# A change to a kernel

A Trainium2 kernel in raw Bass. Each change is traced through the code before it is run; then its result is given, and at the end why.

## The inputs

From the reference program:

~~~python
kernel_name = 'mk_lm_tower_d1_tok_ids512_r4_c87c1f'
~~~

The reference program's inputs, by name, type and shape:

~~~text
x: int32 [2, 2048]
L0_tok_W: float32 [128, 50257]
L0_tok_b: float32 [128]
L0_attn_w_qkv: float32 [128, 384]
L0_attn_w_out: float32 [128, 128]
L0_attn_b_out: float32 [128]
L0_attn_norm_g: float32 [1, 8, 1, 1]
L0_attn_norm_b: float32 [1, 8, 1, 1]
L0_ffn_ln_g: float32 [128]
L0_ffn_ln_b: float32 [128]
L0_ffn_Wq: float32 [128, 128]
L0_ffn_Wk: float32 [128, 128]
L0_ffn_Wv: float32 [128, 128]
L0_ffn_Wo: float32 [128, 128]
L0_ffn_qn_g: float32 [64]
L0_ffn_kn_g: float32 [64]
L0_ffn_gate_W: float32 [128, 8]
L0_ffn_gate_b: float32 [8]
L0_ffn_W1: float32 [8, 128, 512]
L0_ffn_b1: float32 [8, 512]
L0_ffn_W2: float32 [8, 512, 128]
L0_ffn_b2: float32 [8, 128]
~~~

## The kernel

This version passes the check below. Parts that the changes do not touch are left out, as marked.

~~~python
from contextlib import ExitStack
import numpy as np
import concourse.bass as bass
from concourse import mybir
F32 = mybir.dt.float32
F16 = mybir.dt.float16
I32 = mybir.dt.int32
ALU = mybir.AluOpType
ACT = mybir.ActivationFunctionType
AX = mybir.AxisListType.X
P = 128
B, N, D = 2, 2048, 128
NT = N // P
T = B * NT
HA, DA = 8, 16
HS, DS = 2, 64
E, FF = 8, 512
FT = FF // P
NQ = N // 512
CH = 512
# ... lines 21 to 24 left out
WS = 64.0
VW = 2 * DS + 1
XW = 2 * DA + 2
C_ID, C_U, C_L, C_LAST, C_ROW, C_HEAD, C_INV, C_POS = 0, 128, 256, 384, 512, 516, 524, 540
C_END = C_POS + NT * D
R_TB, R_BO, R_GB, R_NG, R_NB = 0, 128, 256, 264, 272
R_END = 280
K_LG, K_LB, K_QG, K_KG, K_B1 = 0, 1, 2, 3, 4
K_END = K_B1 + E * FT
def tower(nc, ids, emb_rows, consts, consts16, rows, cols, w_qkv, w_out, w_sm, w_o, w_gate, w12_rows, b2, out):
    with ExitStack() as ctx:
        def sb(name, shape, dt=F32):
            return ctx.enter_context(nc.sbuf_tensor(name, shape, dt))
# ... lines 38 to 41 left out
        row = sb("row", [P, R_END])
        col = sb("col", [P, K_END])
        idx = sb("idx", [P, T], I32)
        wqkv = sb("wqkv", [P, 3, D])
        wout = sb("wout", [P, D])
# ... lines 47 to 53 stand in the diff
        ln_eps, l2_eps = eps[:, 0:2], eps[:, 2:10]
        credit = sb("credit", [P, 16])
        h_all = sb("h_all", [P, T, D])
        kh = sb("kh", [P, B * N], F16)
        kl = sb("kl", [P, B * N], F16)
        qh = sb("qh", [P, B * N], F16)
        ql = sb("ql", [P, B * N], F16)
        v16 = sb("v16", [P, T, HS, VW], F16)
        y2 = sb("y2", [P, B * N])
        yhi = y2[:, 0:B * N // 2].bitcast(F16)
        ylo = y2[:, B * N // 2:].bitcast(F16)
        arena = sb("arena", [P, 2 * E * FF])
        w12 = arena[:].bitcast(F16).rearrange("p (w z d) -> p w z d", z=2, d=D)
        ident = cst[:, C_ID:C_ID + P]
        upper = cst[:, C_U:C_U + P]
# ... lines 69 to 74 left out
        neg_qk = [c16[:, (4 + z) * P:(5 + z) * P] for z in range(2)]
# ... lines 76 to 78 left out
        def early(*dims):
            n = int(np.prod(dims))
            piece = room[:, taken[0]:taken[0] + n]
            taken[0] += n
            assert taken[0] <= 8448
# ... lines 84 to 116 left out
        qk2 = sb("qk2", [P, B, 4 * DS])
        ss = sb("ss", [P, 2, 3, B * 4])
        qkn = sb("qkn", [P, B, 4 * DS])
        mx = sb("mx", [P, 2, 4, NQ, HS])
        mpad = sb("mpad", [P, 4, HS, DS], F16)
        later = [0]
        def late(n, dt=F32):
            piece = room[:, later[0]:later[0] + n]
            later[0] += n
            assert later[0] <= 8448
            return piece.bitcast(F16) if dt == F16 else piece
        p32 = late(QR * CH).rearrange("p (i t) -> p i t", t=CH)
        phi = late(PR * CH // 2, F16).rearrange("p (i t) -> p i t", t=CH)
        plo = late(PR * CH // 2, F16).rearrange("p (i t) -> p i t", t=CH)
        oT, y32 = late(CH), late(CH)
        qm = late(CH, F16).rearrange("p (i t) -> p i t", t=CH)
        rl = sb("rl", [P, HS, 4])
# ... lines 134 to 140 stand in the diff
        hid = cst[:, C_POS:C_POS + 4 * CH].rearrange("p (u t) -> p u t", u=4)
        hhi = sqf[:, 0:2 * CH].bitcast(F16).rearrange("p (u t) -> p u t", u=4)
        hlo = sqf[:, 2 * CH:4 * CH].bitcast(F16).rearrange("p (u t) -> p u t", u=4)
        gs = sb("gs", [P, B * NQ, 4, E])
        ps = ctx.enter_context(nc.psum_tensor("ps", [P, 8, 512], F32))
        names = """load_c load_a load_w load_s load_stage load_stage1 whigh_ready wlow_ready setup stats veps
# ... lines 147 to 149 left out
            st2_link agg2 rr_ready x2_ready x2T_ps hxT_sb qkv2_ps sqqk ss_ready rn_ready qkn_ready
            vhi_ready vlo_ready qkd_ps hi_ready lo_ready sm_ps sm_used max_link mneg mrow_ps mrow_sb s_ps
            s_used p_ready plo_pool plo_dve pv_done o_link o_used oT_ps oT_sb y_ps yhi_ready ylo_ready
            lg_ps lg_link lg_ready eg_ready gate_ready gT_ps gT_sb b2_ps h2_ready hid_ps hid_ready hhi_ready
            hlo_even hlo_odd l2_link x_sb v_link ao_link w2_done eo_used stored"""
        S = {name: sem(name) for name in names.split()}
        GATHERED = [sem(f"gathered{c}") for c in range(NT)]
        NPIECE = 2 * E * FF // 512
# ... lines 158 to 165 left out
        LAST = B * NQ - 1
        NEXP = B * NQ * E
# ... lines 168 to 171 left out
        def _(sp):
            sp.dma_start(idx[:], ids).then_inc(S["load_c"], 16)
            sp.dma_start(row[:], rows).then_inc(S["load_a"], 16)
# ... lines 175 to 182 left out
            sp.dma_start(wgate[:], w_gate).then_inc(S["load_s"], 16)
            sp.dma_start(b2s[:], b2).then_inc(S["load_s"], 16)
# ... lines 185 to 190 left out
            for m in range(B * NQ):
                c, b = m // B, m % B
                sp.wait_ge(S["eo_used"], (m + 1) * E * 4 + 8)
                for r in range(4):
                    t = b * N + c * CH + r * P
# ... lines 196 to 198 left out
        def _(pool):
# ... lines 200 to 212 left out
            def front(c, par):
                pool.wait_ge(S["stats"], c + 1)
                g.tensor_tensor(rs[par][:], mv[par][:, :, 1], ln_eps, ALU.add).then_inc(S["veps"], 1)
                pool.wait_ge(S["veps"], c + 1)
                g.tensor_tensor(rs[par][:], rs[par][:], mhalf[:, 0:B], ALU.pow).then_inc(S["rstd"], 1)
            def out_bias(c):
                pool.wait_ge(S["xn_ready"], c + 1)
                g.tensor_tensor(h_all[:, ds(2 * c, 2), :], h_all[:, ds(2 * c, 2), :],
                                row[:, R_BO:R_BO + D].unsqueeze(1).to_broadcast([P, B, D]),
                                ALU.add).then_inc(S["hb_ready"], 1)
            def state_add(c):
                for b in range(B):
                    pool.wait_ge(S["sgc_ready"], 2 * c + b + 1)
                    g.tensor_tensor(sg[:, b], sg[:, b], sgc[:, b], ALU.add).then_inc(S["sg_ready"], 1)
            def coefs(c):
# ... lines 228 to 231 left out
                g.tensor_tensor(sm[:, 5], sm[:, 4], row[:, R_NG:R_NG + HA].unsqueeze(1).to_broadcast([P, B, HA]),
# ... lines 233 to 236 left out
                g.tensor_tensor(sm[:, 7], row[:, R_NB:R_NB + HA].unsqueeze(1).to_broadcast([P, B, HA]), sm[:, 6],
                                ALU.subtract).then_inc(S["coef"], 1)
            def weights_low(n):
                piece = w12[:, 4 * n:4 * n + 4]
                pool.wait_ge(S["whigh_ready"], n + 1)
                g.tensor_tensor(piece[:, :, 1, :], scaled[n % 2].rearrange("p (w d) -> p w d", d=D),
                                piece[:, :, 0, :], ALU.subtract).then_inc(S["wlow_ready"], 1)
# ... lines 244 to 253 left out
            g.memset(v16[:, :, :, DS:DS + 1], 1.0).then_inc(S["setup"], 1)
# ... lines 255 to 281 left out
            def l2_factors(c):
                par = c % 2
                pool.wait_ge(S["ss_ready"], c + 1)
                g.tensor_tensor(ss[:, par, 1], ss[:, par, 0], l2_eps, ALU.add).then_inc(S["l2_link"], 1)
# ... lines 286 to 308 left out
            def low_y(m):
                pool.wait_ge(S["yhi_ready"], m + 1)
                g.tensor_tensor(ylo[:, m * CH:(m + 1) * CH], y32, yhi[:, m * CH:(m + 1) * CH],
                                ALU.subtract).then_inc(S["ylo_ready"], 1)
# ... lines 313 to 328 left out
        def _(act):
# ... lines 330 to 368 left out
            def weights_high(n):
                act.wait_ge(S[STAGED[n % 2]], 16 * (n // 2 + 1))
                a.activation(w12[:, 4 * n:4 * n + 4, 0, :], stage[n % 2].rearrange("p (w d) -> p w d", d=D),
                             ACT.Copy, scale=WS)
                a.activation(scaled[n % 2], stage[n % 2], ACT.Copy, scale=WS).then_inc(S["whigh_ready"], 1)
# ... lines 374 to 413 left out
            def normed_T(c):
                act.wait_ge(S["x2T_ps"], c + 1)
                a.activation(hxT[c % 2].rearrange("p b t -> p (b t)"), ps[:, x2_bank(c), 0:B * P],
                             ACT.Identity, bias=col[:, K_LB:K_LB + 1], scale=col[:, K_LG:K_LG + 1]
                             ).then_inc(S["hxT_sb"], 1)
            def squares(c):
# ... lines 420 to 426 left out
                a.copy(v16[:, 2 * c:2 * c + B, :, 0:DS],
                       ps[:, q:q + B, 2 * D:3 * D].rearrange("p b (h d) -> p b h d", h=HS)).then_inc(S["vhi_ready"], 1)
            def high_qk(c):
                act.wait_ge(S["qkd_ps"], c + 1)
                bank = t_bank(c)
                a.activation(chunk(qh, c), ps[:, bank, 0:2 * P].rearrange("p (b t) -> p b t", b=B),
                             ACT.Copy, scale=qkg8[:])
                a.activation(chunk(kh, c), ps[:, bank, 2 * P:].rearrange("p (b t) -> p b t", b=B),
                             ACT.Copy, scale=col[:, K_KG:K_KG + 1]).then_inc(S["hi_ready"], 1)
# ... lines 436 to 453 left out
            def max_row(it):
                act.wait_ge(S["mrow_ps"], it + 1)
                a.copy(qm[:, it % 2], ps[:, 5, :]).then_inc(S["mrow_sb"], 1)
            def out_part(m, j):
                if j == 1:
                    act.wait_ge(S["oT_ps"], m + 1)
                    a.copy(oT, ps[:, 5, :]).then_inc(S["oT_sb"], 1)
                if j == 2:
                    act.wait_ge(S["y_ps"], m + 1)
                    if m:
                        act.wait_ge(S["ylo_ready"], m)
                    a.copy(y32, ps[:, 5, :])
                    a.copy(yhi[:, m * CH:(m + 1) * CH], ps[:, 5, :]).then_inc(S["yhi_ready"], 1)
                if j == 3:
                    act.wait_ge(S["lg_ready"], m + 1)
# ... lines 469 to 475 stand in the diff
                    lo = STEPS[s][2] * P
                    for i in (2 * s, 2 * s + 1):
                        act.wait_ge(S["s_ps"], s + 1)
                        if i >= QR:
# ... lines 480 to 492 left out
                for m in range(LAST):
                    if s - YAT[m] in ACT_Y:
                        out_part(m, ACT_Y.index(s - YAT[m]) + 1)
            a.preload_act_table(ACT.Gelu_apprx_tanh)
            for n in range(NEXP):
                for f in range(FT):
                    k = n % E * FT + f
                    act.wait_ge(S["hid_ps"], n * FT + f + 1)
                    act.wait_ge(S["hlo_even" if f % 2 == 0 else "hlo_odd"], 2 * n + f // 2 + 1)
                    a.activation(hid[:, f], ps[:, HBANK[f], :], ACT.Gelu_apprx_tanh,
                                 bias=col[:, K_B1 + k:K_B1 + k + 1], scale=1.0 / WS).then_inc(S["hid_ready"], 1)
                    if n * FT + f in ACT_AT:
                        out_part(LAST, ACT_AT.index(n * FT + f) + 1)
        @block.vector
        def _(dve):
# ... lines 508 to 511 left out
            def token_bias(c0, c1):
                v.tensor_tensor(pos[:, c0:c1], pos[:, c0:c1], row[:, R_TB:R_TB + D].unsqueeze(1).to_broadcast([P, c1 - c0, D]),
                                ALU.add).then_inc(S["pos_ready"], 1)
# ... lines 515 to 517 left out
            def embed(c, par):
                h = h_all[:, ds(2 * c, 2), :]
                dve.wait_ge(GATHERED[c], 16 * B)
                v.tensor_tensor(h, h, cst[:, ds(C_POS + c * D, D)].unsqueeze(1).to_broadcast([P, B, D]),
                                ALU.add).then_inc(S["front_link"], 1)
# ... lines 523 to 532 left out
            def normed(c, par):
                dve.wait_ge(S["rstd"], c + 1)
                dve.wait_ge(S["stats"], c + 1)
                for b in range(B):
                    last = v.tensor_scalar(xn[par][:, b], h_all[:, ds(2 * c + b, 1), :].rearrange("p a d -> p (a d)"),
                                           mv[par][:, b, 0:1], rs[par][:, b:b + 1], ALU.subtract, ALU.mult)
                last.then_inc(S["xn_ready"], 1)
            def state_out(c, b, first=False):
# ... lines 541 to 543 left out
                v.tensor_tensor(sgc[:, b].rearrange("p (h w) -> p h w", w=XW),
                                ps[:, 7, 0:HA * XW].rearrange("p (h w) -> p h w", w=XW),
                                head.unsqueeze(2).to_broadcast([P, HA, XW]), ALU.mult).then_inc(S["sgc_ready"], 1)
            def h1_out(c):
# ... lines 548 to 550 left out
                v.tensor_tensor(h, ps[:, 0, B * P:].rearrange("p (b d) -> p b d", b=B), h, ALU.add
# ... lines 552 to 556 left out
            v.tensor_reduce(x0[:], xnT[0], AX, ALU.add
# ... lines 558 to 562 left out
            v.tensor_scalar(qkg8[:], col[:, K_QG:K_QG + 1], float(DS) ** 0.5, None, ALU.mult).then_inc(S["pos_ready"], 1)
# ... lines 564 to 566 left out
            def link(ins):
                nonlocal links
# ... lines 569 to 571 left out
            low_h = lower.unsqueeze(1).to_broadcast([P, HA, P])
# ... lines 573 to 578 left out
            for b in range(B):
                dve.wait_ge(S["dt_sb"], b + 1)
                link(v.tensor_reduce(sm[:, 1, b], dtm[:, b], AX, ALU.add))
                link(v.tensor_scalar(sm[:, 0, b], sm[:, 1, b], inv0, None, ALU.mult))
                for h in range(HA):
                    last = v.scalar_tensor_tensor(dtm[:, b, h], dtm[:, b, h], sm[:, 0, b, h:h + 1], lower,
                                                  ALU.subtract, ALU.mult)
# ... lines 586 to 589 left out
            link(v.tensor_reduce(sm[:, 1, 1], sq[:, 1], AX, ALU.add))
            dve.wait_ge(S["sq_act"], 1)
            v.tensor_scalar(sm[:, 3], sm[:, 1], inv0, DOT_EPS, ALU.mult, ALU.add).then_inc(S["var_ready"], 1)
            for b in range(B):
                state_out(0, b, first=True)
            def outputs(c, cur, first=False):
# ... lines 596 to 602 left out
                v.tensor_tensor(ao2.rearrange("p b (h e) -> p b h e", e=DA),
                                V1[cur].rearrange("p b (h e) -> p b h e", e=DA),
                                shift.unsqueeze(3).to_broadcast([P, B, HA, DA]), ALU.mult
                                ).then_inc(S["ao_link"], 1)
                dve.wait_ge(S["ao_link"], c + 1)
                v.tensor_tensor(ao, ao, ao2, ALU.add).then_inc(S["ao_ready"], 1)
            def variances(c, cur):
# ... lines 610 to 614 left out
                v.tensor_scalar(sm[:, 0].unsqueeze(3), SUMS[cur][:, :, :, 2 * DA:2 * DA + 1], inv, None, ALU.mult
                                ).then_inc(S["core_link"], 1)
                dve.wait_ge(S["core_link"], k + 1)
                v.tensor_reduce(ab[:], prod.rearrange("p b (h e) -> p b h e", e=DA), AX, ALU.add
# ... lines 619 to 622 left out
                v.scalar_tensor_tensor(sm[:, 1], ab[:], inv, sm[:, 2], ALU.mult, ALU.subtract
                                       ).then_inc(S["v_link"], 1)
                dve.wait_ge(S["v_link"], c)
                v.tensor_scalar(sm[:, 3], sm[:, 1], 0.0, DOT_EPS, ALU.max, ALU.add).then_inc(S["var_ready"], 1)
            def masked(c, b):
                dve.wait_ge(S["dt_ps"], 2 * c + b + 1)
                dve.wait_ge(S["x_ps"], 2 * c + b - 1)
                v.tensor_tensor(dtm[:, b], ps[:, 3:5, :].rearrange("p z (h j) -> p (z h) j", j=P),
                                upper.unsqueeze(1).to_broadcast([P, HA, P]), ALU.mult).then_inc(S["dt_sb"], 1)
            def stats2(c):
# ... lines 633 to 642 left out
                v.tensor_scalar(rr[:, c, 0], mv2[:, c, :, 1], 1.0 + LN_EPS, LN_EPS * LN_EPS, ALU.mult, ALU.add
# ... lines 644 to 666 left out
            def normed2(c):
                par = c % 2
                dve.wait_ge(S["rr_ready"], c + 1)
                for b in range(B):
                    last = v.tensor_scalar(x2[par][:, b], h_all[:, 2 * c + b, :],
                                           mv2[:, c, b, 0:1], rr[:, c, 1, b:b + 1], ALU.subtract, ALU.mult)
                last.then_inc(S["x2_ready"], 1)
            def sum_squares(c):
                dve.wait_ge(S["sqqk"], c + 1)
                v.tensor_reduce(ss[:, c % 2, 0], qk2[:].rearrange("p b (g e) -> p (b g) e", e=DS), AX, ALU.add
                                ).then_inc(S["ss_ready"], 1)
            def low_v(c):
                q = QB[c % 2]
                dve.wait_ge(S["vhi_ready"], c + 1)
                v.tensor_tensor(v16[:, 2 * c:2 * c + B, :, DS + 1:],
                                ps[:, q:q + B, 2 * D:3 * D].rearrange("p b (h e) -> p b h e", h=HS),
                                v16[:, 2 * c:2 * c + B, :, 0:DS], ALU.subtract).then_inc(S["vlo_ready"], 1)
            def unit_qk(c):
# ... lines 685 to 688 left out
                v.tensor_tensor(qkn[:].rearrange("p b (g e) -> p b g e", e=DS),
                                ps[:, q:q + B, 0:4 * DS].rearrange("p b (g e) -> p b g e", e=DS),
                                ss[:, c % 2, 2].rearrange("p (b g) -> p b g", b=B).unsqueeze(3)
                                .to_broadcast([P, B, 4, DS]), ALU.mult).then_inc(S["qkn_ready"], 1)
            def low_qk(c):
                bank = t_bank(c)
                dve.wait_ge(S["hi_ready"], c + 1)
                v.scalar_tensor_tensor(chunk(ql, c), ps[:, bank, 0:2 * P].rearrange("p (b t) -> p b t", b=B),
                                       qkg8[:], chunk(qh, c), ALU.mult, ALU.subtract)
                v.scalar_tensor_tensor(chunk(kl, c), ps[:, bank, 2 * P:].rearrange("p (b t) -> p b t", b=B),
                                       col[:, K_KG:K_KG + 1], chunk(kh, c), ALU.mult, ALU.subtract
                                       ).then_inc(S["lo_ready"], 1)
# ... lines 701 to 712 left out
            sum_squares(0)
            masked(NT - 1, 1)
            low_v(0)
            stats2(NT - 3)
            outputs(NT - 2, 0)
# ... lines 718 to 729 stand in the diff
                    dve.wait_ge(S["sm_used"], k + 1)
                    if it:
                        dve.wait_ge(S["mrow_ps"], it)
                    v.tensor_reduce(mpad[:, :, :, 0], mx[:, it % 2, :, 0:c + 1].rearrange("p r k h -> p r h k"), AX, ALU.max
                                    ).then_inc(S["mneg"], 1)
            def single_max(i):
                r, h = i // HS, i % HS
# ... lines 737 to 762 left out
            for c in range(BTAIL):
                step_b(c)
            unit_qk(NT - 2)
            low_qk(NT - 3)
            def out_part(m, j):
# ... lines 768 to 783 stand in the diff
                    dve.wait_ge(S["b2_ps"], m + 1)
                    hc = h_all[:, ds(8 * (m // 2) + m % 2, 4, step=2), :]
                    v.tensor_tensor(hc, ps[:, 5, :].rearrange("p (r d) -> p r d", r=4), hc, ALU.add
                                    ).then_inc(S["h2_ready"], 1)
            def head_out(it):
# ... lines 789 to 791 left out
                o = ps[:, 6:8, 0:4 * (DS + 1)].rearrange("p h (r e) -> p h r e", r=4)
                v.reciprocal(rl[:], o[:, :, :, DS]).then_inc(S["o_link"], 1)
                dve.wait_ge(S["o_link"], it + 1)
                v.tensor_tensor(och[:].rearrange("p r (h d) -> p h r d", h=HS), o[:, :, :, 0:DS],
                                rl[:].unsqueeze(3).to_broadcast([P, HS, 4, DS]), ALU.mult).then_inc(S["o_used"], 1)
            for s in range(NSTEP + LAG + 8):
                if s == 0:
                    unit_qk(NT - 1)
                    low_qk(NT - 2)
                for part in MSLOT.get(s, ())[:1]:
                    row_max(*part, (0, 1))
                if s == 1:
                    low_qk(NT - 1)
                for it in range(len(ITEMS)):
                    if s == OAT[it]:
                        head_out(it)
                for i in (2 * s, 2 * s + 1):
                    if s < NSTEP and not on_pool(i):
                        lo = STEPS[s][2] * P
                        dve.wait_ge(S["p_ready"], i + 1)
                        if i >= PR:
                            dve.wait_ge(S["pv_done"], i - PR + 1)
                        v.tensor_tensor(plo[:, i % PR, lo:], p32[:, i % QR, lo:], phi[:, i % PR, lo:], ALU.subtract
                                        ).then_inc(S["plo_dve"], 1)
                for part in MSLOT.get(s, ())[1:]:
                    row_max(*part, (0, 1))
                for m in range(LAST):
                    if s - YAT[m] in DVE_Y:
                        out_part(m, DVE_Y.index(s - YAT[m]) + 3)
            dve.wait_ge(S["wlow_ready"], NPIECE)
            def add_rows(n, r):
                m = n // E
                hr = h_all[:, (m // 2) * 8 + m % 2 + 2 * r, :]
                if r == 0 and n % E == 0:
                    dve.wait_ge(S["h2_ready"], m + 1)
# ... lines 827 to 830 left out
                v.scalar_tensor_tensor(hr, ps[:, EBANK[n % 2], r * D:(r + 1) * D], gs[:, m, r, n % E:n % E + 1], hr,
                                       ALU.mult, ALU.add).then_inc(S["eo_used"], 1)
            def halves(n, f):
# ... lines 834 to 841 left out
                v.tensor_tensor(hlo[:, f], hid[:, f], hhi[:, f], ALU.subtract
                                ).then_inc(S["hlo_even" if f % 2 == 0 else "hlo_odd"], 1)
            for n in range(NEXP):
                for f in range(FT):
                    halves(n, f)
                    if n * FT + f in DVE_AT:
                        out_part(LAST, DVE_AT.index(n * FT + f) + 3)
# ... lines 849 to 851 left out
        def _(pe):
            t_ = nc.tensor
            def mm(o, l, r, start=True, stop=True):
                return t_.matmul(o, l, r, start=start, stop=stop, skip_group_check=True)
            def xn_T(c, par, first=False):
# ... lines 857 to 860 left out
                for b in range(B):
                    last = t_.transpose(ps[:, 0, b * P:(b + 1) * P], xn[par][:, b], ident)
                last.then_inc(S["xnT_ps"], 1)
            def project(c, par, first=False):
# ... lines 865 to 867 left out
                mm(ps[:, 1, 0:B * P], wqkv[:, 0], xnT[par].rearrange("p b t -> p (b t)"))
                mm(ps[:, 1, B * P:], wqkv[:, 1], xsT[par].rearrange("p b t -> p (b t)")).then_inc(S["qkT_ps"], 1)
            def project_rows(c, par, b, first=False):
                if not (first and b == 0):
                    pe.wait_ge(S["qkv_sb"], 2 * c + b)
                mm(ps[:, 2, 0:D], xnT[par][:, b], wqkv[:, 0])
                mm(ps[:, 2, 2 * D:3 * D], xnT[par][:, b], wqkv[:, 2])
                mm(ps[:, 2, D:2 * D], xsT[par][:, b], wqkv[:, 1]).then_inc(S["qkv_ps"], 1)
            def out_T(c):
                pe.wait_ge(S["ao_ready"], c + 1)
                for b in range(B):
                    last = t_.transpose(ps[:, 0, (B + b) * P:(B + b + 1) * P], ao[:, b], ident)
                last.then_inc(S["aoT_ps"], 1)
            def out_project(c):
                pe.wait_ge(S["aoT_sb"], c + 1)
                for b in range(B):
                    last = mm(ps[:, 0, (B + b) * P:(B + b + 1) * P], aoT[:, b], wout[:])
                last.then_inc(S["pr_ps"], 1)
            def dots(par, b, still, moving, bank=3):
                for z in range(2):
                    half = slice(z * 64, (z + 1) * 64)
                    last = mm(ps[:, bank + z, :].rearrange("p (v t) -> p v t", v=4), still[par][half, b], moving[par][half, :, b])
                last.then_inc(S["dt_ps"], 1)
            def sums(c, par, b, first=False, state=True):
# ... lines 892 to 894 left out
                mm(ps[:, 5 + b, 0:D].rearrange("p (h e) -> p h e", e=DA), upper, kv[par][:, b, :, DA:2 * DA], stop=first)
                if not first:
                    mm(ps[:, 5 + b, 0:D], last_row, V1[1 - par][:, b], start=False)
                    pe.wait_ge(S["sg_ready"], 2 * c + b - 1)
                    mm(ps[:, 5 + b, D:D + HA * XW], qT[par][:, b], sg[:, b], start=False)
# ... lines 900 to 903 left out
                mm(ps[:, 7, 0:HA * XW], qk[par][:, b, D:], kv[par][:, b].rearrange("p h w -> p (h w)")
# ... lines 905 to 921 left out
            for b in range(B):
# ... lines 923 to 925 left out
                for h in range(HA):
                    last = t_.transpose(ps[:, 3 + h // 4, h % 4 * P:(h % 4 + 1) * P], dtm[:, b, h], ident)
# ... lines 928 to 931 left out
                for h in range(HA):
                    at = D + h * XW + DA
                    last = mm(ps[:, 5 + b, at:at + DA], dtm[:, b, h], kv[0][:, b, h, DA:2 * DA], start=False)
                last.then_inc(S["x_ps"], 1)
            xn_T(2, 0, first=True)
            def step_a(c, nxt, more=True, first=False):
# ... lines 938 to 947 left out
                for b in range(B):
                    pe.wait_ge(S["dt_sb"], 2 * c + b + 1)
                    for h in range(HA):
                        at = D + h * XW
                        last = mm(ps[:, 5 + b, at:at + XW], dtm[:, b, h], kv[cur][:, b, h], start=False)
# ... lines 953 to 966 left out
            def normed_T(c):
# ... lines 968 to 982 left out
                for b in range(B):
                    last = t_.transpose(ps[:, x2_bank(c), b * P:(b + 1) * P], x2[c % 2][:, b], ident)
                last.then_inc(S["x2T_ps"], 1)
            def project2(c, samples=range(B)):
# ... lines 987 to 991 left out
                if c >= 2:
                    pe.wait_ge(S["qkn_ready"], c - 1)
                    pe.wait_ge(S["vlo_ready"], c - 1)
                for b in samples:
                    last = mm(ps[:, QB[c % 2] + b, 0:3 * D], hxT[c % 2][:, b], wsm[:])
                if b == B - 1:
                    last.then_inc(S["qkv2_ps"], 1)
            def unit_T(c):
                pe.wait_ge(S["qkn_ready"], c + 1)
# ... lines 1001 to 1007 stand in the diff
                                        qkn[:, b, i // 2 * P:(i // 2 + 1) * P], ident)
                last.then_inc(S["qkd_ps"], 1)
            c, cur = NT - 1, 1
            normed_T(0)
# ... lines 1012 to 1019 left out
            for b in range(B):
                pe.wait_ge(S["dt_sb"], 2 * c + b + 1)
                for h in range(HA):
                    at = D + h * XW
                    last = mm(ps[:, 5 + b, at:at + XW], dtm[:, b, h], kv[cur][:, b, h], start=False)
# ... lines 1025 to 1031 left out
            def step_b(c):
                if c + 2 < NT:
                    pe.wait_ge(S["qkn_ready"], c + 1)
# ... lines 1035 to 1044 left out
                if 0 <= c - 5 < 8:
                    row_scores((c - 5) // HS, (c - 5) % HS)
            def mask(o, z, h, negative):
                half = slice(h * DS, (h + 1) * DS)
                return mm(o, spread16[z][half], negative[z][half], start=False)
            def row_scores(r, h):
                if (r, h) == (0, 0):
                    pe.wait_ge(S["hi_ready"], 4)
                else:
                    pe.wait_ge(S["sm_used"], 2 * r + h)
                half, w = slice(h * DS, (h + 1) * DS), (r + 1) * P
                mm(ps[:, 5, 0:w], qh[half, r * P:w], kh[half, 0:w], stop=False)
                for z in range(2):
# ... lines 1058 to 1071 stand in the diff
                    half = slice(h * DS, (h + 1) * DS)
                    last = mm(ps[:, 3 + h, 0:w], qh[half, q:q + P], kh[half, at:at + w], stop=kb < c)
                if kb == c:
                    for z in range(2):
                        for h in range(HS):
                            last = mask(ps[:, 3 + h, w - P:w], z, h, neg_qk)
                last.then_inc(S["sm_ps"], 1)
# ... lines 1079 to 1085 stand in the diff
                if it:
                    pe.wait_ge(*bank5)
                for r in range(4):
                    last = mm(ps[:, 5, r * P:(r + 1) * P], mpad[:, r].rearrange("p h e -> p (h e)"), minus16)
                last.then_inc(S["mrow_ps"], 1)
                if it:
                    bank5 = S["mrow_sb"], it + 1
            def scores(s):
                it, kt, r0, diag = STEPS[s]
                c, b = ITEMS[it]
                if s == 0:
                    pe.wait_ge(S["hxT_sb"], NT)
                    pe.wait_ge(S["lo_ready"], 4)
                if s < 2:
                    pe.wait_ge(S["qkn_ready"], NT - 1)
                    pe.wait_ge(S["vlo_ready"], NT - 1)
                if s == FIRST[2]:
                    pe.wait_ge(S["lo_ready"], NT)
                if s:
                    pe.wait_ge(S["s_used"], 2 * s - 1)
                lo, at = r0 * P, b * N + kt * P
                q0 = b * N + c * CH
                for still, moving in ((kh, qh), (kl, qh), (kh, ql)):
                    for h in range(HS):
                        half = slice(h * DS, (h + 1) * DS)
                        mm(ps[:, (2 * s + h) % 3, lo:], still[half, at:at + P], moving[half, q0 + lo:q0 + CH],
                           start=still is kh and moving is qh, stop=False)
                if diag:
                    for z in range(2):
                        for h in range(HS):
                            mask(ps[:, (2 * s + h) % 3, lo:lo + P], z, h, neg_kq)
                if s in FIRST:
                    pe.wait_ge(S["mrow_sb"], it + 1)
                for h in range(HS):
                    half = slice(h * DS, (h + 1) * DS)
                    last = mm(ps[:, (2 * s + h) % 3, lo:], onehot[half], qm[half, it % 2, lo:], start=False)
                last.then_inc(S["s_ps"], 1)
            def out_part(m, j):
                nonlocal bank5
                if j == 1:
                    pe.wait_ge(*bank5)
                    pe.wait_ge(S["o_used"], m + 1)
                    for r in range(4):
                        last = t_.transpose(ps[:, 5, r * P:(r + 1) * P], och[:, r], ident)
                    last.then_inc(S["oT_ps"], 1)
                    bank5 = S["oT_sb"], m + 1
                if j == 2:
                    pe.wait_ge(*bank5)
                    pe.wait_ge(S["oT_sb"], m + 1)
                    mm(ps[:, 5, :], wo[:], oT).then_inc(S["y_ps"], 1)
                    bank5 = S["yhi_ready"], m + 1
# ... lines 1137 to 1160 stand in the diff
                it, kt, r0, diag = STEPS[s]
# ... lines 1162 to 1169 stand in the diff
                pe.wait_ge(S[low_sem(i)], low_count(i))
                vt = v16[:, 2 * kt + b, h, :]
                for r in range(r0, 4):
                    o = ps[:, 6 + h, r * (DS + 1):(r + 1) * (DS + 1)]
                    mm(o, phi[:, i % PR, r * P:(r + 1) * P], vt[:, 0:DS + 1], start=first and r == 0)
                    mm(o[:, 0:DS], phi[:, i % PR, r * P:(r + 1) * P], vt[:, DS + 1:], start=False)
                    last = mm(o, plo[:, i % PR, r * P:(r + 1) * P], vt[:, 0:DS + 1], start=False)
                last.then_inc(S["pv_done"], 1)
            max_row(0)
            for s in range(NSTEP + LAG + 6):
                if s < NSTEP:
# ... lines 1181 to 1198 stand in the diff
            pe.wait_ge(S["sm_used"], NMAX)
            pe.wait_ge(S["o_used"], len(ITEMS))
            def up(n, f):
                pe.wait_ge(S["hid_ready"], n * FT + f + 1)
                if n % E == 0 and f == 0:
                    pe.wait_ge(S["ylo_ready"], n // E + 1)
                w = n % E * FT + f
                y = slice(n // E * CH, (n // E + 1) * CH)
                o = ps[:, HBANK[f], :]
                mm(o, w12[:, w, 0, :], yhi[:, y], stop=False)
                mm(o, w12[:, w, 0, :], ylo[:, y], start=False, stop=False)
                mm(o, w12[:, w, 1, :], yhi[:, y], start=False).then_inc(S["hid_ps"], 1)
            def down(n, f):
# ... lines 1212 to 1214 left out
                w = E * FT + n % E * FT + f
                for r in range(4):
                    o = ps[:, EBANK[n % 2], r * D:(r + 1) * D]
                    hi, lo = hhi[:, f, r * P:(r + 1) * P], hlo[:, f, r * P:(r + 1) * P]
                    mm(o, hi, w12[:, w, 0, :], start=(f == 0 and r == 0), stop=False)
                    mm(o, hi, w12[:, w, 1, :], start=False, stop=False)
                    last = mm(o, lo, w12[:, w, 0, :], start=False, stop=f == FT - 1)
# ... lines 1222 to 1224 left out
            for n in range(NEXP):
                for f in range(FT):
                    if f == 0:
                        up(n, FT - 1)
                    elif n + 1 < NEXP:
                        up(n + 1, f - 1)
# ... lines 1231 to 1236 stand in the diff
    k = 8
    for it, (c, b) in enumerate(items):
        first.append(len(steps))
        steps += [(it, 4 * c + d, d, True) for d in range(4)] + [(it, kt, 0, False) for kt in range(4 * c)]
        if it:
# ... lines 1242 to 1248 stand in the diff
        left = [(sum(p[0] <= it for p in parts) - done, due[it] - s) for it in range(1, len(items)) if due[it] >= s]
        credit += max((n / (d + 1) for n, d in left), default=0)
        count = max([int(credit + 1e-6)] + [n - 2 * d for n, d in left])
        for part in parts[done:done + count]:
            mslot.setdefault(s, []).append(part)
        done, credit = done + count, max(credit - count, 0)
    assert done == len(parts)
    for it in range(1, len(items)):
        assert max(s for s, ps in mslot.items() for p in ps if p[0] == it) <= due[it]
    rat = {first[it] - 1: it for it in range(1, len(items))}
# ... lines 1259 to 1280 stand in the diff
    return i < 2 * 16 or (i % 4 != 3 if i < 2 * (NSTEP - 18) else i % 2 == 0)
def low_sem(i):
    return "plo_pool" if on_pool(i) else "plo_dve"
def low_count(i):
    return sum(on_pool(j) == on_pool(i) for j in range(i + 1))
def constants():
    c = np.zeros((P, C_END), np.float32)
    i = np.arange(P)
    c[:, C_ID:C_ID + P] = np.eye(P)
# ... lines 1290 to 1292 left out
    c[:, C_ROW:C_ROW + 4] = i[:, None] // DA % 4 == np.arange(4)[None, :]
    c[:, C_HEAD:C_HEAD + HA] = i[:, None] // DA == np.arange(HA)[None, :]
    where = np.arange(NT)[None, :] * P + i[:, None] + 1
    c[:, C_INV:C_INV + NT] = 1.0 / where
    place = np.arange(1, N + 1, dtype=np.float32)[:, None]
    k = np.arange(D)
    exponent = (np.where(k % 2 == 0, k, k + 1).astype(np.float32) / np.float32(D)).astype(np.float32)
    angle = (place / np.power(np.float32(10000.0), exponent)).astype(np.float32)
    pe = np.where(k % 2 == 0, np.cos(angle), np.sin(angle)).astype(np.float32)
    c[:, C_POS:C_END] = pe.reshape(NT, P, D).transpose(1, 0, 2).reshape(P, NT * D)
    c16 = np.zeros((P, K16, P), np.float16)
    c16[:, 0] = -np.eye(P)
    c16[[0, DS], 1] = 1.0
    for z in range(2):
        src = z * DS + i % DS
        c16[i, 2 + z, src] = 1.0
        c16[:, 4 + z] = np.where(i[None, :] > src[:, None], NEG, 0.0)
        c16[:, 6 + z] = np.where(src[:, None] > i[None, :], NEG, 0.0)
    c16 = c16.reshape(P, K16 * P)
    return c, c16
def kernel(**inputs):
    import concourse.bacc as _bacc
    from concourse import mybir as _mybir
    from concourse.bass_utils import run_bass_kernel_spmd as _run
    a = {k: np.asarray(v) for k, v in inputs.items()}
    c, c16 = constants()
    rows = np.concatenate([a["L0_tok_b"], a["L0_attn_b_out"], a["L0_ffn_gate_b"],
                           a["L0_attn_norm_g"].reshape(-1), a["L0_attn_norm_b"].reshape(-1)])
# ... lines 1321 to 1326 stand in the diff
        "consts": c, "consts16": c16,
        "rows": np.broadcast_to(rows[None, :], (P, R_END)),
        "cols": cols,
        "w_qkv": a["L0_attn_w_qkv"], "w_out": a["L0_attn_w_out"],
        "w_sm": np.concatenate([a["L0_ffn_Wq"], a["L0_ffn_Wk"], a["L0_ffn_Wv"]], axis=1),
        "w_o": a["L0_ffn_Wo"], "w_gate": a["L0_ffn_gate_W"],
# ... lines 1333 to 1339 stand in the diff
    args = [nc.dram_tensor(k, v.shape, _mybir.dt.from_np(v.dtype), kind="ExternalInput").ap()
            for k, v in arrays.items()]
    args.append(nc.dram_tensor("out", (B * N, D), F32, kind="ExternalOutput").ap())
    tower(nc, *args)
    r = _run(nc, [arrays], core_ids=[0])
    return r.results[0]["out"].reshape(B, N, D)
~~~

## The check

Each version is built for the chip and then run in the instruction-level simulator with its race detector on. The run must end, and the outputs must be finite and agree with the reference within bounds. A version can fail by a data race, a semaphore race, a deadlock, NaN or inf, wrong values, a read of memory that it has not written, or a refusal by the build. The simulator fills memory that was never written with NaN and refuses most reads of bytes that still belong to an earlier tile.

## Change 1, to the kernel above

~~~diff
--- before.py
+++ after.py
@@ -47,7 +47,7 @@
         wsm = sb("wsm", [P, 3 * D])
         wo = sb("wo", [P, D])
         wgate = sb("wgate", [P, E])
-        b2s = sb("b2s", [E, D])
+        b2s = sb("b2s", [4 * E, 4 * D])
         mhalf = sb("mhalf", [P, 16])
         qkg8 = sb("qkg8", [P, 1])
         eps = sb("eps", [P, 10])
@@ -134,7 +134,7 @@
         och = sb("och", [P, 4, D])
         gt = sb("gt", [P, 2, 4, E])
         gl = sb("gl", [P, 3, 4])
-        gT = sb("gT", [E, CH])
+        gT = sb("gT", [4 * E, P])
         sqf = sq[:].rearrange("p b h j -> p (b h j)")
         stage = [sqf[:, 0:512], sqf[:, 512:1024]]
         scaled = [qkn[:].rearrange("p b e -> p (b e)"), qk2[:].rearrange("p b e -> p (b e)")]
@@ -469,7 +469,7 @@
                     a.activation(gt[:, 1], gt[:, 0], ACT.Exp).then_inc(S["eg_ready"], 1)
                 if j == 4:
                     act.wait_ge(S["gT_ps"], m + 1)
-                    a.activation(gT[:], ps[0:E, 5, :], ACT.Copy, scale=WS).then_inc(S["gT_sb"], 1)
+                    a.activation(gT[:], ps[0:4 * E, 5, 0:P], ACT.Copy, scale=WS).then_inc(S["gT_sb"], 1)
             max_row(0)
             for s in range(NSTEP + LAG + 6):
                 if s < NSTEP:
@@ -718,12 +718,17 @@
             normed2(2)
             dve.wait_ge(S["wlow_ready"], NEARLY)
             def row_max(it, r, kb, w, k, heads):
-                dve.wait_ge(S["sm_ps"], k + 1)
                 if it >= 2 and (r, kb) == (0, 0):
                     dve.wait_ge(S["mneg"], it - 1)
-                if len(heads) == 1:
-                    v.tensor_reduce(mx[:, it % 2, r, kb, heads[0]:heads[0] + 1], ps[:, 5, 0:w], AX, ALU.max).then_inc(S["sm_used"], 1)
+                if it == 0 or it in ALONE:
+                    for h in heads:
+                        g = k + h if it else k
+                        dve.wait_ge(S["sm_ps"], g + 1)
+                        v.tensor_reduce(mx[:, it % 2, r, kb, h:h + 1], ps[:, 3 + g % 2 if it else 5, 0:w], AX, ALU.max
+                                        ).then_inc(S["sm_used"], 1)
+                    k = g
                 else:
+                    dve.wait_ge(S["sm_ps"], k + 1)
                     v.tensor_reduce(mx[:, it % 2, r, kb], ps[:, 3:5, 0:w], AX, ALU.max).then_inc(S["sm_used"], 1)
                 c = ITEMS[it][0]
                 if (r, kb, heads[-1]) == (3, c, HS - 1):
@@ -768,16 +773,19 @@
                 if j == 3:
                     lg = ps[:, 5, 0:4 * E].rearrange("p (r e) -> p r e", e=E)
                     dve.wait_ge(S["lg_ps"], m + 1)
-                    v.tensor_reduce(gl[:, 0], lg, AX, ALU.max).then_inc(S["lg_link"], 1)
-                    dve.wait_ge(S["lg_link"], 3 * m + 1)
-                    v.tensor_tensor(gt[:, 0], lg, gl[:, 0].unsqueeze(2).to_broadcast([P, 4, E]), ALU.subtract
+                    v.tensor_tensor(gt[:, 0], lg, row[:, R_GB:R_GB + E].unsqueeze(1).to_broadcast([P, 4, E]), ALU.add
+                                    ).then_inc(S["lg_link"], 1)
+                    dve.wait_ge(S["lg_link"], 4 * m + 1)
+                    v.tensor_reduce(gl[:, 0], gt[:, 0], AX, ALU.max).then_inc(S["lg_link"], 1)
+                    dve.wait_ge(S["lg_link"], 4 * m + 2)
+                    v.tensor_tensor(gt[:, 0], gt[:, 0], gl[:, 0].unsqueeze(2).to_broadcast([P, 4, E]), ALU.subtract
                                     ).then_inc(S["lg_ready"], 1)
                 if j == 4:
                     dve.wait_ge(S["eg_ready"], m + 1)
                     v.tensor_reduce(gl[:, 1], gt[:, 1], AX, ALU.add).then_inc(S["lg_link"], 1)
-                    dve.wait_ge(S["lg_link"], 3 * m + 2)
+                    dve.wait_ge(S["lg_link"], 4 * m + 3)
                     v.reciprocal(gl[:, 2], gl[:, 1]).then_inc(S["lg_link"], 1)
-                    dve.wait_ge(S["lg_link"], 3 * m + 3)
+                    dve.wait_ge(S["lg_link"], 4 * m + 4)
                     v.scalar_tensor_tensor(gs[:, m], gt[:, 1], 1.0 / WS, gl[:, 2].unsqueeze(2).to_broadcast([P, 4, E]),
                                            ALU.mult, ALU.mult).then_inc(S["gate_ready"], 1)
                 if j == 5:
@@ -1001,7 +1009,7 @@
                 if c >= 2:
                     pe.wait_ge(S["lo_ready"], c - 1)
                 if c == NT - 1:
-                    pe.wait_ge(S["mrow_sb"], 1)
+                    pe.wait_ge(S["vlo_ready"], NT)
                 for i in range(4):
                     b = i % 2
                     last = t_.transpose(ps[:, t_bank(c), i * P:(i + 1) * P],
@@ -1058,14 +1066,27 @@
                     last = mask(ps[:, 5, w - P:w], z, h, neg_qk)
                 last.then_inc(S["sm_ps"], 1)
             guard = None
+            def lone_scores(it, r, kb, w, k, h):
+                nonlocal guard
+                c, b = ITEMS[it]
+                q, at, g = b * N + c * CH + r * P, b * N + kb * CH, k + h
+                half = slice(h * DS, (h + 1) * DS)
+                if g < 10:
+                    pe.wait_ge(S["lo_ready"], NT - 1)
+                else:
+                    pe.wait_ge(S["sm_used"], g - 1)
+                if it == 2 and (r, kb) == (0, 0):
+                    pe.wait_ge(S["hi_ready"], NT)
+                last = mm(ps[:, 3 + g % 2, 0:w], qh[half, q:q + P], kh[half, at:at + w], stop=kb < c)
+                if kb == c:
+                    for z in range(2):
+                        last = mask(ps[:, 3 + g % 2, w - P:w], z, h, neg_qk)
+                last.then_inc(S["sm_ps"], 1)
+                guard = S["sm_used"], g + 1
             def pair_scores(it, r, kb, w, k):
                 nonlocal guard
                 c, b = ITEMS[it]
                 q, at = b * N + c * CH + r * P, b * N + kb * CH
-                if it == 1 and k == 8:
-                    pe.wait_ge(S["lo_ready"], NT - 1)
-                if it == 2 and (r, kb) == (0, 0):
-                    pe.wait_ge(S["hi_ready"], NT)
                 if guard:
                     pe.wait_ge(*guard)
                 for h in range(HS):
@@ -1079,7 +1100,7 @@
                 guard = S["sm_used"], k + 1
             for c in range(BTAIL):
                 step_b(c)
-            bank5 = S["lo_ready"], NT
+            bank5 = S["mrow_sb"], 1
             def max_row(it):
                 nonlocal bank5
                 pe.wait_ge(S["mneg"], it + 1)
@@ -1137,24 +1158,20 @@
                 if j == 3:
                     pe.wait_ge(*bank5)
                     pe.wait_ge(S["yhi_ready"], m + 1)
-                    mm(ps[:, 5, 0:4 * E].rearrange("p (r e) -> p r e", e=E), upper[0:1, :],
-                       row[0:1, R_GB:R_GB + E].unsqueeze(1).to_broadcast([1, 4, E]), stop=False)
                     for r in range(4):
-                        last = mm(ps[:, 5, r * E:(r + 1) * E], y32[:, r * P:(r + 1) * P], wgate[:], start=False)
+                        last = mm(ps[:, 5, r * E:(r + 1) * E], y32[:, r * P:(r + 1) * P], wgate[:])
                     last.then_inc(S["lg_ps"], 1)
                     bank5 = S["lg_ready"], m + 1
                 if j == 4:
                     pe.wait_ge(*bank5)
                     pe.wait_ge(S["gate_ready"], m + 1)
-                    for r in range(4):
-                        last = t_.transpose(ps[0:E, 5, r * P:(r + 1) * P], gs[:, m, r], ident)
-                    last.then_inc(S["gT_ps"], 1)
+                    t_.transpose(ps[0:4 * E, 5, 0:P], gs[:, m].rearrange("p r e -> p (r e)"), ident).then_inc(S["gT_ps"], 1)
                     bank5 = S["gT_sb"], m + 1
                 if j == 5:
                     pe.wait_ge(*bank5)
                     pe.wait_ge(S["gT_sb"], m + 1)
                     for r in range(4):
-                        last = mm(ps[:, 5, r * D:(r + 1) * D], gT[:, r * P:(r + 1) * P], b2s[:])
+                        last = mm(ps[:, 5, r * D:(r + 1) * D], gT[:], b2s[:, r * D:(r + 1) * D])
                     last.then_inc(S["b2_ps"], 1)
                     bank5 = S["h2_ready"], m + 1
             def values(s, h):
@@ -1162,8 +1179,7 @@
                 b = ITEMS[it][1]
                 first = s in FIRST
                 if s == 0 and h == 0:
-                    pe.wait_ge(S["qkn_ready"], NT)
-                    pe.wait_ge(S["vlo_ready"], NT)
+                    pe.wait_ge(S["lo_ready"], NT)
                 if first and it and h == 0:
                     pe.wait_ge(S["o_used"], it)
                 i = 2 * s + h
@@ -1181,18 +1197,27 @@
                     scores(s)
                 if s < 2:
                     unit_T(NT - 2 + s)
+                lone = [(*part, h) for part in MSLOT.get(s, ()) if part[0] in ALONE for h in range(HS)]
+                pairs = [part for part in MSLOT.get(s, ()) if part[0] not in ALONE]
+                assert not (lone and pairs)
+                for part in lone[:1]:
+                    lone_scores(*part)
                 if s in RAT:
                     max_row(RAT[s])
                 if LAG <= s < NSTEP + LAG:
                     values(s - LAG, 0)
-                for part in MSLOT.get(s, ())[:1]:
+                for part in lone[1:2]:
+                    lone_scores(*part)
+                for part in pairs[:1]:
                     pair_scores(*part)
                 if LAG <= s < NSTEP + LAG:
                     values(s - LAG, 1)
+                for part in lone[2:]:
+                    lone_scores(*part)
                 for m in range(LAST):
                     if s - YAT[m] in PE_Y:
                         out_part(m, PE_Y.index(s - YAT[m]) + 1)
-                for part in MSLOT.get(s, ())[1:]:
+                for part in pairs[1:]:
                     pair_scores(*part)
             pe.wait_ge(S["wlow_ready"], NPIECE)
             pe.wait_ge(S["s_used"], 2 * NSTEP)
@@ -1231,6 +1256,7 @@
                     down(n, f)
                     if n * FT + f in PE_AT:
                         out_part(LAST, PE_AT.index(n * FT + f) + 1)
+ALONE = (1, 2)
 def plan():
     items = [(c, b) for c in range(NQ) for b in range(B)]
     steps, first, parts = [], [], []
@@ -1242,7 +1268,7 @@
             for kb in range(c + 1):
                 for r in range(4):
                     parts.append((it, r, kb, CH if kb < c else (r + 1) * P, k))
-                    k += 1
+                    k += HS if it in ALONE else 1
     due = [None, 2, 6] + [f - 3 for f in first[3:]]
     mslot, done, credit = {}, 0, 0.0
     for s in range(1, len(steps)):
@@ -1259,22 +1285,22 @@
     o_at = [e - 1 + LAG for e in first[1:] + [len(steps)]]
     y_at = []
     for m in range(len(items)):
-        y_at.append(max(o_at[m], y_at[-1] + 8) if m else o_at[0])
+        y_at.append(max(o_at[m], y_at[-1] + 9) if m else o_at[0])
     return items, steps, first, mslot, rat, o_at, y_at
 BTAIL = NT - 2
 PR, QR = 6, 6
 WLATE = [52, 60, 66]
 LAG = 2
 K16 = 8
-PE_Y, ACT_Y, DVE_Y = [1, 2, 3, 6, 7], [1, 2, 4, 6], [3, 5, 8]
+PE_Y, ACT_Y, DVE_Y = [1, 2, 3, 7, 8], [1, 2, 4, 7], [3, 5, 9]
 ITEMS, STEPS, FIRST, MSLOT, RAT, OAT, YAT = plan()
 NSTEP = len(STEPS)
-NMAX = 8 + sum(len(p) for p in MSLOT.values())
+NMAX = 8 + sum(HS if part[0] in ALONE else 1 for parts in MSLOT.values() for part in parts)
 PE_AT, ACT_AT, DVE_AT = [1, 6, 11, 18, 23], [5, 10, 16, 22], [12, 16, 24]
 def chunk(x, c):
     return x[:].rearrange("p (b t) -> p b t", b=B)[:, :, c * P:(c + 1) * P]
 def t_bank(c):
-    return 5 if c == NT - 1 else 3 + c % 2
+    return 6 if c == NT - 1 else 3 + c % 2
 def x2_bank(c):
     return {0: 1, 1: 7, 2: 5}.get(c, 0)
 def on_pool(i):
@@ -1321,6 +1347,10 @@
     cols = np.concatenate([a["L0_ffn_ln_g"][:, None], a["L0_ffn_ln_b"][:, None],
                            np.tile(a["L0_ffn_qn_g"], 2)[:, None], np.tile(a["L0_ffn_kn_g"], 2)[:, None],
                            a["L0_ffn_b1"].reshape(E * FT, P).T], axis=1)
+    b2 = np.zeros((4, E, 4, D), np.float32)
+    for r in range(4):
+        b2[r, :, r] = a["L0_ffn_b2"]
+    b2 = b2.reshape(4 * E, 4 * D)
     arrays = {
         "ids": a["x"].reshape(B, NT, P).transpose(2, 1, 0).reshape(P, T),
         "emb_rows": a["L0_tok_W"].T,
@@ -1333,7 +1363,7 @@
         "w12_rows": np.concatenate([a["L0_ffn_W1"].transpose(1, 0, 2).reshape(D, E * FF),
                                     a["L0_ffn_W2"].reshape(E * FT, P, D).transpose(1, 0, 2).reshape(P, E * FT * D)],
                                    axis=1),
-        "b2": a["L0_ffn_b2"],
+        "b2": b2,
     }
     arrays = {k: np.ascontiguousarray(v) for k, v in arrays.items()}
     nc = _bacc.Bacc("TRN2", target_bir_lowering=False, num_devices=1)
~~~

### Trace

1. The diff, in order.
- b2s grows to [32, 512], and gT becomes [32, 128]. ACT copies ps[0:32, 5, 0:128].
- row_max on DVE handles items 0 and ALONE=(1, 2) head by head, in bank 5 or 3+g%2, with sm_ps and sm_used counted per head.
- DVE out_part j=3 adds the gate bias from row, and lg_link now counts 4 per m.
- unit_T(15) waits vlo_ready 16, and its bank (t_bank) goes from 5 to 6.
- PE gains lone_scores, and pair_scores loses two waits.
- bank5 starts as (mrow_sb, 1).
- The gate bias matmul goes, one transpose replaces four, and b2 becomes block diagonal.
- values(0,0) waits lo_ready 16.
- The PE loop is rearranged. k steps by 2 for ALONE.
- y_at spacing goes from 8 to 9. PE_Y is [1,2,3,7,8], ACT_Y [1,2,4,7] and DVE_Y [3,5,9]. NMAX is recounted, and the host builds b2.

2. Gate operands. The transpose input gs[:, m] is [128, 32], so the output is 32 partitions by 128 columns, row r*8+e. b2[r, :, r] is the only nonzero block, so gT.T @ b2s[:, r*128:(r+1)*128] picks token block r only. gT and b2s both span 32 partitions. b2s is written whole by the load of b2. These values agree with the old ones.

3. lg_link. Per m the increments are the add, the reduce, the sum and the reciprocal, four in all. The waits are 4m+1, 4m+2, 4m+3 and 4m+4. For m=0 they are 1..4 and for m=7 they are 29..32. The in-place subtract on gt[:, 0] follows the wait on the reduce. The bias is now added by DVE before the max, and each lg matmul starts and stops alone in its own columns. This closes.

4. Bank 6 for unit_T(15). Does anything still hold it? unit_T waits qkn_ready 16 and vlo_ready 16, the same counts values(0,0) used to wait for before banks 6 and 7. values(0,0) at step 2 now waits lo_ready 16, after DVE's low_qk(15), which itself waits for ACT's hi_ready. The QB lines are left out, but the counts match the old guards.

5. Plan sizes. Items have c=0,0,1,1,2,2,3,3, so their step counts are 4,4,8,8,12,12,16,16. first = 0,4,8,16,24,36,48,64 and there are 80 steps. Cumulative parts from item 1 are 4,12,20,32,44,60,76. At s=1 the rate is max(4/2, 12/6)=2, and steps 1..6 take two parts each, which ends items 1 and 2 exactly. lone therefore has four entries in steps 1..6 and never mixes with pairs. k runs 8,10,..,30, then 32..95. NMAX = 8+24+64 = 96, which agrees.

6. lone_scores against row_max. g=8 uses bank 3 and g=9 bank 4, both after lo_ready 15. g=10 waits sm_used 9, which is the reader of g=8 on bank 3. g=31 waits sm_used 30, the reader of g=29. The first pair (k=32) waits guard sm_used 32. At step 1 DVE needs lone[0] and lone[1], both issued by PE before step 2's values(0,0) waits lo_ready 16. No cycle is met there.

7. The new schedule of y_at. o_at = first[m+1]+1 gives 5,9,17,25,37,49,65,81. y_at: 5, max(9,14)=14, max(17,23)=23, 32, 41, 50, 65. RAT has keys 3,7,15,23,35,47,63. For m=0, PE runs parts at 6,7,8,12,13 and DVE at 8,10,14. For m=1, PE runs them at 15,16,17,21,22 and DVE at 17,19,23. For m=2 the DVE part j=5 is at 32.

8. Can a PE wait on bank5 need a DVE release that lies later in DVE's own step? After j=5 PE sets `bank5 = S["h2_ready"], m + 1`, and max_row does `if it: pe.wait_ge(*bank5)`. At s=15, max_row(3) waits h2_ready 1, made by DVE at the end of step 14. That needs only work PE issued through step 14, so it closes.

9. At s=23, PE's latest bank5 setting is from out_part(1,5) at s=22, namely (h2_ready, 2). RAT[23] = 4, since first[4]-1 = 23. So after scores(23) PE enters max_row(4): mneg 5 is met (step 10 counts it) and then h2_ready 2 is awaited. That increment comes from DVE's out_part(1,5), where s-14 = 9, at the end of DVE's step 23.

10. What precedes it on DVE in step 23? `for part in MSLOT.get(s, ())[:1]: row_max(...)` is near the head of the step. Is MSLOT[23] empty? From s=7 with 12 parts done, the rates are 20/15, 19/14, 18/13 and so on, and the counts are 1,1,2,1,1,2,1,1,2,1,2,1,1,2,1 for s=7..21. These bring done to 32 at s=21, which also completes item 4's maxima and mneg 5. Credit is about 0.285. At s=22 the item-6 rate 28/24 brings it to 1.45 and one part is taken. At s=23, 27/23 brings it to 1.63, and again one part is taken. MSLOT[23] holds one part of item 5.

11. That part is not in ALONE, so DVE waits `sm_ps` at k+1. Its only producer is pair_scores in PE's step 23, placed after `if s in RAT: max_row(RAT[s])` and after values(21, 0). PE is held at h2_ready 2, which is behind this very row_max in DVE's program order. Could an earlier increment satisfy sm_ps? It rises by one per score group, all groups are issued in k order by PE, and this k has not been issued. The wait cannot pass.

12. Old spacing as a cross-check: y_at 5,13,21 with DVE's j=5 at +8 gave 13,21,29, none of them a RAT key. The new +9 offset gives 14,23,32,41,50,59, and 23 is a key. The cycle depends on no timing, since both queues are served in order.

13. Other sites: RAT 35 falls after PE part (3,2) at 34, whose release is yhi_ready 4 on ACT at step 34. RAT 47 follows part (4,3), released by lg_ready at 44. Neither closes a cycle. The forecast is a deadlock in step 23: PE on h2_ready ≥ 2 in max_row(4), and DVE on sm_ps in row_max, on every schedule. No earlier fault was found.

Verdict before the run: it deadlocks (chance of passing: 4 in 100).

### Result

The version deadlocked.

~~~text
DeadlockException: Deadlock detected!
simulate(): machine quiescent with 42 timeline(s) still parked — deadlock:
  core 0 I-1924: parked on SemWait { wait: SyncWait { sync_type: semaphore, id: 168, ant_name: Some("mrow_ps"), wait_mode: sem_ge_imm, wait_value: Some(5), wait_reg: None }, receive_overhead_ns: 8 }
  core 0 I-4738: parked on SemWait { wait: SyncWait { sync_type: semaphore, id: 164, ant_name: Some("sm_ps"), wait_mode: sem_ge_imm, wait_value: Some(54), wait_reg: None }, receive_overhead_ns: 7 }
  core 0 I-782: parked on SemWait { wait: SyncWait { sync_type: semaphore, id: 172, ant_name: Some("p_ready"), wait_mode: sem_ge_imm, wait_value: Some(47), wait_reg: None }, receive_overhead_ns: 8 }
  core 0 I-9031: parked on SemWait { wait: SyncWait { sync_type: semaphore, id: 191, ant_name: Some("h2_ready"), wait_mode: sem_ge_imm, wait_value: Some(2), wait_reg: None }, receive_overhead_ns: 29 }
[cut]
~~~

## Trying a fix

Steps 9 to 11 found this: `sm_ps` 54 is the row_max for k=53 in step 23, and `h2_ready` 2 is PE's max_row(4) wait. `DVE_Y` ending in 9 set it off. Part 5's release must fall in PE's own step, y_at+8, before any later max_row.

~~~diff
--- before.py
+++ after.py
@@ -1293,5 +1293,5 @@
 LAG = 2
 K16 = 8
-PE_Y, ACT_Y, DVE_Y = [1, 2, 3, 7, 8], [1, 2, 4, 7], [3, 5, 9]
+PE_Y, ACT_Y, DVE_Y = [1, 2, 3, 7, 8], [1, 2, 4, 7], [3, 5, 8]
 ITEMS, STEPS, FIRST, MSLOT, RAT, OAT, YAT = plan()
 NSTEP = len(STEPS)
~~~

DVE's part 5 now ends step 22 for m=1 and needs only `b2_ps` 2, which PE issues in step 22 before its later pairs. Every bank 5 release of an output part then lies in the step of its PE part, so the max_row calls at 35, 47 and 63 close too. No semaphore count or slot changes. What remains is a race or wrong value in the left-out lines or in bank 6, which the deadlock could have hidden. Chance of passing: 85 in 100.

The patched version passed the check.

The run confirms that the cycle is gone; the patched version was not run on a chip. The patch cures the fault and gives up the one-step slack of DVE's part 5, while the spacing of 9 stays. "must fall in PE's own step" overstates: by the code, a release at y_at+9 closes no cycle for m=0 or m=2, in steps 14 and 32, which hold no max_row. "No semaphore count or slot changes" is false: DVE's slot moves from 9 to 8. "Every bank 5 release" fails for m=7, placed by `PE_AT`, `ACT_AT` and `DVE_AT`.

## Why change 1 failed

The deciding rule comes from the code: each queue meets its waits in program order, and here each increment stands behind its own engine's wait for the other increment. Before the change DVE's part 5 shared no step with a RAT key, so the release was never queued behind scores that PE's max_row held back. The Trainium skill on debugging hangs names an unsatisfiable set of semaphore waits as a cause of kernel hangs, so a chip would hang too; not run.

The trace in hindsight. Steps 9 to 11 decided it and hold. The recount agrees: 12 parts after step 6, 20 more through step 21, then one each in steps 22 and 23. Item 3 takes k 32 to 39 and item 4 takes 40 to 51, so step 23 holds k = 53.

Step 12 holds as well: the old releases for m = 0, 1, 2 fell at 13, 21 and 29. Step 4 rested partly on the left-out QB lines. The patched version keeps the bank 6 move and the gate changes of steps 2 to 4, and its passing run shows no fault in them. The trace named no second fault, and none appeared.

To carry over. When a change shifts slots in a hand-written schedule across in-order queues, list each place where one engine waits for another's increment, and check that the instruction that gives it does not stand behind a wait for work that the first engine issues only after its own wait, directly or through a third engine.
